# A change to a kernel

A Trainium2 kernel in raw Bass. Each change is traced through the code before it is run; then its result is given, and at the end why.

## The inputs

From the reference program:

~~~python
kernel_name = 'mk_decoder_preln_d1_seqx_r4_b7de1d'
~~~

The reference program's inputs, by name, type and shape:

~~~text
x: float32 [2, 512, 1024]
ctx_4096: float32 [2, 1024, 1024]
L0_attn_W_in: float32 [4096, 1024]
L0_attn_conv_w: float32 [2048, 4]
L0_attn_conv_b: float32 [2048]
L0_attn_Wx: float32 [96, 2048]
L0_attn_dt_ln_w: float32 [64]
L0_attn_b_ln_w: float32 [16]
L0_attn_c_ln_w: float32 [16]
L0_attn_Wdt: float32 [2048, 64]
L0_attn_dt_bias: float32 [2048]
L0_attn_A: float32 [2048, 16]
L0_attn_D_param: float32 [2048]
L0_attn_W_out: float32 [1024, 2048]
L0_xattn_x1_scale: float32 [1]
L0_xattn_x1_zp: float32 [1]
L0_xattn_x2_scale: float32 [1]
L0_xattn_x2_zp: float32 [1]
L0_ffn_w_gate: float32 [2752, 1024]
L0_ffn_w_up: float32 [2752, 1024]
L0_ffn_w_down: float32 [1024, 2752]
~~~

## The kernel

This version passes the check below. Parts that the changes do not touch are left out, as marked.

~~~python
from contextlib import ExitStack
import numpy as np
import concourse.bass as bass
from concourse import mybir
F32 = mybir.dt.float32
BF16 = mybir.dt.bfloat16
ALU = mybir.AluOpType
ACT = mybir.ActivationFunctionType
AX_X = mybir.AxisListType.X
P = 128
BATCH, L, H = 2, 512, 1024
TOK = BATCH * L
KC = H // P
TT = L // P
D, N, R, TAPS = 2048, 16, 64, 4
DC = D // P
GD = 4
GROUPS = DC // GD
# ... lines 19 to 21 left out
OC = (INTER + P - 1) // P
OLAST = INTER - (OC - 1) * P
LN_EPS, RMS_EPS = 1e-5, 1e-6
QMAX, SMIN = 127.0, 1e-8
ROUND = 12582912.0
# ... lines 27 to 32 left out
def mixer(nc, keep, x, wu, wg, chan, wxT, wdtT, lnw, woutT, u_dram, bt_dram, yT_dram, attn_dram):
    ctx = ExitStack()
    with ctx:
        def sb(name, shape, dt=F32):
            return ctx.enter_context(nc.sbuf_tensor(name, shape, dt))
        def sem(name):
            return ctx.enter_context(nc.semaphore(name))
        def group_rows(lo):
            return keep.wout[:, lo:lo + 2, :].rearrange("p a (c t) -> p (a c) t", t=L)
        xT = keep.wout[:, 0:KC, :]
        cbuf = group_rows(KC)
        ubuf = group_rows(KC + 2)
        w_ring = keep.wout[:, KC + 4:KC + 6, :]
# ... lines 46 to 48 left out
        b_row = keep.sx[:, :].rearrange("p (i t) -> p i t", i=2)
# ... lines 50 to 53 left out
        wg_buf = keep.codes_space[:, :].rearrange("p (k d) -> p k d", k=KC)
        y_out = sb("y_out", [P, 2, L])
        ident = keep.ident
# ... lines 57 to 65 left out
        stats = sb("stats", [P, 2, 6])
        mv = sb("mv", [P, TOK // P, 2])
        rstd = sb("rstd", [P, TOK // P])
# ... lines 69 to 83 left out
        bank_m = ctx.enter_context(nc.psum_tensor("bank_m", [P, 512], F32))
# ... lines 85 to 148 left out
        def gate_range(G, n):
            first = EARLY_GATE * KC if G == 0 else 0
            lo, per = (9, 3) if G == 0 else (4, 3) if G == GROUPS - 1 else (8, 5)
            return tuple(min(max(first + per * (n + d - lo), first), TT * KC) for d in (0, 1))
# ... lines 153 to 173 left out
        def _(sp):
# ... lines 175 to 230 left out
            def load_wout(lo, hi, part):
                sp.dma_start(keep.wout[:, lo:hi, :], woutT[lo:hi].rearrange("c p j -> p c j")).then_inc(wout_in[part], 16)
# ... lines 233 to 302 left out
        def _(pe):
# ... lines 304 to 313 left out
            def u_part(i, lo, hi):
                b = i // DC
                if lo == 0:
# ... lines 317 to 326 left out
                for k in range(lo, hi):
                    last = pe.matmul(u_bank(i)[:, :], w_ring[:, i % 2, k * P:k * P + P], xT[:, k, b * L:b * L + L],
                                     start=(k == 0), stop=(k == KC - 1))
                if hi == KC:
# ... lines 331 to 359 left out
            def gate_part(G, lo, hi):
                b = G // GROUPS
                for q in range(lo, hi):
# ... lines 363 to 369 left out
                    if k == 0 and t == 1:
                        if b == 0:
                            pe.wait_ge(conv_tap, 3 * (DC + (GD * (G + 1) if G else 0)))
                        elif G > GROUPS:
# ... lines 374 to 378 left out
            def turn_ud(G):
                pe.wait_ge(ud_done, G + 1)
                for t in range(TT):
                    if G >= 1:
                        pe.wait_ge(mac_done, mac(N * G - 1, t))
                    elif t == 0:
# ... lines 385 to 406 left out
            def wout_part(w, lo, hi):
                for c in range(lo, hi):
# ... lines 409 to 422 left out
            def wout_last(lo, hi):
                for c in range(lo, hi):
# ... lines 425 to 429 left out
                    elif c < KC and c % 4 == 0:
                        pe.wait_ge(wout_in[1 + c // 4], 16)
                    for half, bank in enumerate((bank_u, bank_s)):
                        last = pe.matmul(bank[:, :], yT_last[c], keep.wout[:, c, half * 512:half * 512 + 512],
                                         start=(c == KC), stop=(c == KC - 1))
                if hi == KC:
# ... lines 436 to 483 left out
        def _(act):
            def ln_evac(f):
                i, half = f // 2, f % 2
                act.wait_ge(ln_turned, f + 1)
                act.activation(xT[:, 4 * half:4 * half + 4, i * P:i * P + P],
                               turn[f % 4][:, :].rearrange("p (k t) -> p k t", k=4), ACT.Copy)\
                    .then_inc(ln_evac_act, 1)
            def conv_first(i):
# ... lines 492 to 498 left out
                act.activation(cbuf[:, i % GD, :], u_bank(i)[:, :], ACT.Identity, bias=col(C_CONVB, c),
                               scale=conv_w[:, c, TAPS - 1:TAPS]).then_inc(conv_start, 1)
# ... lines 501 to 505 left out
            def copy_proj(b):
# ... lines 507 to 510 left out
                act.activation(ssm[:, :], bank_s[0:S3, :], ACT.Copy).then_inc(projT_done, 1)
            zc = [0]
            def z_link(ins):
                zc[0] += 1
                ins.then_inc(z_step, 1)
                act.wait_ge(z_step, zc[0])
            def softplus(G, j):
# ... lines 518 to 522 left out
                act.activation(z, bank_m[:, :], ACT.Identity, bias=col(C_DTB, GD * (G % GROUPS) + j))\
# ... lines 524 to 527 left out
                z_link(act.activation(t, t, ACT.Exp, scale=-1.0))
                act.activation(t, t, ACT.Ln, bias=1.0).then_inc(soft_done, 1)
            def times_d(G):
                act.wait_ge(du_done, GD * (G + 1))
                for j in range(GD):
                    last = act.activation(ubuf[:, j, :], ubuf[:, j, :], ACT.Copy, scale=col(C_D, GD * (G % GROUPS) + j))
                last.then_inc(ud_done, 1)
            def decay(s):
# ... lines 536 to 542 left out
                for j in range(GD):
                    last = act.activation(dA[:, s % 2, j, 1:L], delta[:, G % 2, j, 1:L], ACT.Exp,
                                          scale=a_col(GD * (G % GROUPS) + j, n))
                last.then_inc(dA_done, 1)
            def init_acc(G):
                if G >= 2:
                    act.wait_ge(y_done, G - 1)
                for t in range(TT):
                    act.wait_ge(turned, bank_turn(G, 0, t))
                    act.activation(acc[:, G % 2, t, :], turn[t][:, :], ACT.Copy).then_inc(acc_init, 1)
            def gate_copy(G, t):
# ... lines 554 to 556 left out
                act.activation(gbuf[:, t, :], gate_bank[t % 2][:, :], ACT.Copy).then_inc(gate_evac, 1)
# ... lines 558 to 561 left out
            def copy_y(G, j):
# ... lines 563 to 566 left out
                act.activation(y_out[:, i % 2, :], bank_m[:, :], ACT.Copy).then_inc(y_evac, 1)
                act.wait_ge(y_evac, i + 1)
                act.sem_inc(bank_m_free, 1)
            def wout_copy(w):
# ... lines 571 to 573 left out
                for half, bank in enumerate((bank_u, bank_s)):
                    o = (o_stage if w < WOUT_BESIDE else o_last)[half]
                    act.activation(o, bank[:, :], ACT.Copy).then_inc(wout_evac, 1)
# ... lines 577 to 628 left out
        def _(pool):
            def times_b(s):
# ... lines 631 to 638 left out
                pool.tensor_tensor(hbuf[:, s % 4, :, :], du[G % 2][:, :, :],
                                   b_row[:, s % 2:s % 2 + 1, :].to_broadcast([P, GD, L]), ALU.mult)\
                    .then_inc(dbu_done, 1)
            def times_u(G, j):
# ... lines 643 to 647 left out
                pool.tensor_tensor(du[G % 2][:, j, :], delta[:, G % 2, j, :], ubuf[:, j, :], ALU.mult)\
                    .then_inc(du_done, 1)
            def gated(G):
                pool.wait_ge(mac_done, mac(N * G + N - 1, TT - 1))
                pool.wait_ge(gate_silu, G + 1)
                pool.tensor_tensor(gbuf[:, :, :], acc[:, G % 2, :, :], gbuf[:, :, :], ALU.mult).then_inc(y_done, 1)
# ... lines 654 to 659 left out
            for b in range(BATCH):
                pool.wait_ge(stat, 4 * TT * (b + 1))
                pool.tensor_tensor(rstd[:, TT * b:TT * b + TT], rstd[:, TT * b:TT * b + TT], mhalf[:, 0:TT],
# ... lines 663 to 686 left out
        def _(dve):
            def ln_stats(i):
                dve.wait_ge(x_in[i], 16)
                for half in range(2):
                    dve.bn_stats(stats[:, half, :], x_view[i][:, half * 512:half * 512 + 512]).then_inc(stat, 1)
                dve.wait_ge(stat, 4 * i + 2)
                dve.bn_aggr(mv[:, i, :], stats[:, :, :]).then_inc(stat, 1)
                dve.wait_ge(stat, 4 * i + 3)
                dve.tensor_scalar(rstd[:, i:i + 1], mv[:, i, 1:2], LN_EPS, None, ALU.add).then_inc(stat, 1)
            def ln_apply(i):
                dve.wait_ge(rstd_done, i // TT + 1)
                dve.tensor_scalar(x_view[i], x_view[i], mv[:, i, 0:1], rstd[:, i:i + 1], ALU.subtract, ALU.mult)\
# ... lines 699 to 704 left out
            def conv_rest(i):
                c = i % DC
                dve.wait_ge(conv_start, i + 1)
                for tap in range(1, TAPS):
# ... lines 709 to 711 left out
                    dve.scalar_tensor_tensor(o, u_bank(i)[:, 0:L - tap], conv_w[:, c, TAPS - 1 - tap:TAPS - tap], o,
                                             ALU.mult, ALU.add).then_inc(conv_tap, 1)
            def add_ssm(Gu):
                b = Gu // GROUPS
                dve.wait_ge(ssm_mm, Gu + 1)
                if Gu % GROUPS == 0:
                    ins = dve.tensor_copy(ssm_sum[:, :], bank_m[0:S3, :])
                else:
                    dve.wait_ge(ssm_added, Gu)
                    ins = dve.tensor_tensor(ssm_sum[:, :], bank_m[0:S3, :], ssm_sum[:, :], ALU.add)
                ins.then_inc(ssm_added, 1)
                dve.wait_ge(ssm_added, Gu + 1)
                dve.sem_inc(bank_m_free, 1)
            nc_ = [0]
            def link(ins):
                nc_[0] += 1
                ins.then_inc(norm_step, 1)
                dve.wait_ge(norm_step, nc_[0])
            def rms_norm(b):
                dve.wait_ge(proj_turned, b + 1)
                v = pn[:, b, :, :]
                link(dve.tensor_copy(v, bank_s[:, 0:TT * S3].rearrange("p (t a) -> p t a", a=S3)))
                link(dve.tensor_tensor(sq, v, v, ALU.mult))
                parts = ((0, R), (R, R + N), (R + N, S3))
                for k, (lo, hi) in enumerate(parts):
                    link(dve.tensor_reduce(rs[:, :, k:k + 1], sq[:, :, lo:hi], AX_X, ALU.add))
                link(dve.tensor_scalar(rs[:, :, 0:1], rs[:, :, 0:1], 1.0 / R, RMS_EPS, ALU.mult, ALU.add))
                dve.tensor_scalar(rs[:, :, 1:3], rs[:, :, 1:3], 1.0 / N, RMS_EPS, ALU.mult, ALU.add)\
                    .then_inc(ms_done, 1)
                dve.wait_ge(rs_done, b + 1)
                for k, (lo, hi) in enumerate(parts):
                    ins = dve.tensor_tensor(v[:, :, lo:hi], v[:, :, lo:hi],
                                            rs[:, :, k:k + 1].to_broadcast([P, TT, hi - lo]), ALU.mult)
                    link(ins)
                dve.tensor_tensor(v, v, lnw_sb[:, :].unsqueeze(1).to_broadcast([P, TT, S3]), ALU.mult)\
                    .then_inc(pn_done, 1)
            def delta_add(G, j):
# ... lines 749 to 751 left out
                dve.scalar_tensor_tensor(z, z, 0.0, soft[:, i % 2, :], ALU.max, ALU.add).then_inc(delta_done, 1)
            def scan(s):
# ... lines 754 to 756 left out
                dve.tensor_tensor_scan(h, dA[:, s % 2, :, :].rearrange("p j t -> p (j t)"), h, 0.0,
                                       ALU.mult, ALU.add).then_inc(scan_done, 1)
            def add_states(s):
                G, n = s // N, s % N
                for t in range(TT):
# ... lines 762 to 766 left out
                    a = acc[:, G % 2, t, :]
                    c = R + N + n
                    dve.scalar_tensor_tensor(a, turn[t][:, :], pn[:, G // GROUPS, t, c:c + 1], a,
                                             ALU.mult, ALU.add).then_inc(mac_done, 1)
            for i in range(TT):
                ln_stats(i)
            for i in range(TT):
                ln_apply(i)
            for i in range(TT, TOK // P):
                ln_stats(i)
            for i in range(TT):
                ln_evac(2 * i + 1)
            for i in range(2):
                conv_rest(i)
            for i in range(TT, TOK // P):
                ln_apply(i)
            for i in range(TT, TOK // P):
                ln_evac(2 * i + 1)
            for g in range(GROUPS):
                for j in range(GD):
                    if GD * g + j >= 2:
                        conv_rest(GD * g + j)
                    if g >= 1 and j == 1:
                        add_ssm(g - 1)
            add_ssm(GROUPS - 1)
            rms_norm(0)
            for j in range(GD):
                delta_add(0, j)
            for G in range(NG):
                b, g = G // GROUPS, G % GROUPS
                for n in range(N):
                    s = N * G + n
                    scan(s)
                    if s >= 1:
                        add_states(s - 1)
                    if b == 0 and 1 <= n <= GD * u_steps(G) and n % u_steps(G) == 0:
                        conv_rest(DC + GD * g + n // u_steps(G) - 1)
                    if G < GROUPS - 1 and n == 14 or G == GROUPS - 1 and n == 6:
                        add_ssm(GROUPS + g)
                    if G == GROUPS - 1 and n == 7:
                        rms_norm(1)
                    if 11 <= n < 11 + GD and G + 1 < NG:
                        delta_add(G + 1, n - 11)
# ... lines 810 to 818 stand in the diff
        def sb(name, shape, dt=F32):
            return ctx.enter_context(nc.sbuf_tensor(name, shape, dt))
        def sem(name):
            return ctx.enter_context(nc.semaphore(name))
        wout = keep.wout
        yT = sb("yT", [P, 2, DC, P])
# ... lines 825 to 831 stand in the diff
        code3 = sb("code3", [P, 2, H], BF16)
        codeT = sb("codeT", [P, 2, KC, P], BF16)
        corr = sb("corr", [P, BATCH, H])
        fix = sb("fix", [P, 2, 512])
        ones = sb("ones", [P, P], BF16)
        identb = sb("identb", [P, P], BF16)
        sc = sb("sc", [P, 16])
        stats = sb("stats2", [P, 2, 2, 6])
        mv = sb("mv2", [P, 2, NT, 2])
        rstd = sb("rstd2", [P, 2, NT])
        mhalf = sb("mhalf2", [P, 1])
        rowfix = sb("rowfix", [P, NT])
# ... lines 844 to 850 stand in the diff
                  for i in range(2)]
        bank_p = [ctx.enter_context(nc.psum_tensor(f"bank_p{i}", [P, 512], F32)) for i in range(2)]
        bank_t = ctx.enter_context(nc.psum_tensor("bank_t", [P, KC, P], BF16))
# ... lines 854 to 863 stand in the diff
        ctx_clip = sem("ctx_clip")
        ctx_code = sem("ctx_code")
        colsum = sem("colsum")
        corr_done = sem("corr_done")
        out_mm = sem("out_mm")
        a_step = sem("a_step")
        x1_done = sem("x1_done")
# ... lines 871 to 876 stand in the diff
        cross_mm = sem("cross_mm")
        c_step = sem("c_step")
        x2_done = sem("x2_done")
        rstd3_done = sem("rstd3_done")
# ... lines 881 to 886 stand in the diff
        s3_spread = sem("s3_spread")
        s3_kept = sem("s3_kept")
        block = ctx.enter_context(nc.Block())
# ... lines 890 to 902 stand in the diff
                    sp.wait_ge(ctx_code, k - 1)
                sp.dma_start(ctx_raw[:, k % 2, :], ctx_in[k * P:k * P + P, :]).then_inc(ctx_load[k % 2], 16)
            def load_yT(i):
                w = i - FIRST
                if w >= 2:
                    sp.wait_ge(out_mm, w - 1)
# ... lines 909 to 915 stand in the diff
            load_x(0)
            load_attn(0)
            load_ctx(0)
            load_ctx(1)
            load_ctx(2)
            load_ctx(3)
            load_x(1)
            load_ctx(4)
            load_attn(1)
            load_ctx(5)
            load_ctx(6)
            load_ctx(7)
            load_x(2)
            load_attn(2)
# ... lines 930 to 949 stand in the diff
                for c in range(lo, hi):
                    for i in tiles:
                        w = i - FIRST
# ... lines 953 to 959 stand in the diff
                        if c == DC - 1:
                            last.then_inc(out_mm, 1)
            def turn_code(i):
                pe.wait_ge(code_done, i + 1)
                if i >= 3:
                    pe.wait_ge(codes_kept, i - 2)
                elif i >= 1:
                    pe.wait_ge(codeT_done, i)
                for k in range(KC):
                    last = pe.transpose(bank_t[:, k, :], code[:, i % 2, k * P:k * P + P], identb[:, :])
                last.then_inc(code_turned, 1)
# ... lines 971 to 991 stand in the diff
                pe.wait_ge(code3_done, i + 1)
                if i + 2 < NT:
                    pe.wait_ge(codeT_done, i + 3)
                else:
                    pe.wait_ge(codes_kept, i)
                    pe.wait_ge(codeT_done, NT)
                if i >= 1:
                    pe.wait_ge(s3_kept, i)
# ... lines 1000 to 1018 stand in the diff
        @block.scalar
        def _(act):
# ... lines 1021 to 1027 stand in the diff
                act.wait_ge(colsum, b + 1)
                for half in range(2):
# ... lines 1030 to 1038 stand in the diff
                    act.wait_ge(cross_mm, i - 1)
# ... lines 1040 to 1048 stand in the diff
                        context_affine(4 * CTX_AT.index(i) + k)
# ... lines 1050 to 1058 stand in the diff
                        context_affine(4 * CTX_AT.index(i) + k)
        @block.gpsimd
        def _(pool):
            def rsqrt(i, which, ready, value, done):
                pool.wait_ge(ready, value)
                r = rstd[:, which, i:i + 1]
                pool.tensor_tensor(r, r, mhalf[:, :], ALU.pow).then_inc(done, 1)
            pool.memset(identb[:, :], 0.0).then_inc(made, 1)
            pool.wait_ge(made, 1)
            pool.affine_select(out=identb[:, :], in_=identb[:, :], compare_op=ALU.not_equal, fill=1.0, base=0,
                               pattern=[[-1, P]], channel_multiplier=1).then_inc(made, 1)
            pool.memset(mhalf[:, :], -0.5).then_inc(made, 1)
            pool.memset(ones[:, :], 1.0).then_inc(made, 1)
            pool.wait_ge(made, 4)
            for i in range(NT + 3):
                if i < NT:
                    rsqrt(i, 0, a_step, 4 * (i + 1), rstd_done)
                if 2 <= i < NT + 2:
                    rsqrt(i - 2, 1, c_step, 4 * (i - 1), rstd3_done)
        @block.vector
        def _(dve):
            nlink = [0]
            def link(ins):
                nlink[0] += 1
                ins.then_inc(scal_step, 1)
                dve.wait_ge(scal_step, nlink[0])
            def context_code(k):
                dve.wait_ge(ctx_affine, k + 1)
                dve.tensor_scalar(ctx_raw[:, k % 2, :], ctx_raw[:, k % 2, :], 0.0, 255.0, ALU.max, ALU.min)\
                    .then_inc(ctx_clip, 1)
                dve.wait_ge(ctx_clip, k + 1)
                dve.tensor_scalar(ctx_q[:, k // KC, k % KC, :], ctx_raw[:, k % 2, :], ROUND, -(ROUND + CENTRE), ALU.add, ALU.add)\
# ... lines 1091 to 1111 stand in the diff
                statistics(i, 0, a_step, 4 * i)
# ... lines 1113 to 1166 stand in the diff
            link(dve.reciprocal(c_(INV2), c_(S2)))
            link(dve.tensor_tensor(c_(S12), c_(S1), c_(S2), ALU.mult))
            link(dve.tensor_scalar(sc[:, R1:R1 + 1], c_(Z1), -CENTRE, None, ALU.add))
            link(dve.tensor_scalar(sc[:, R2:R2 + 1], c_(Z2), -CENTRE, None, ALU.add))
            link(dve.tensor_scalar(sc[:, NR1:NR2 + 1], sc[:, R1:R2 + 1], -1.0, None, ALU.mult))
            link(dve.tensor_scalar(c_(KRR), c_(R1), c_(R2), float(H), ALU.mult, ALU.mult))
            for i in range(NT + 3):
                if i == 1:
                    for k in range(4):
                        context_code(4 + k)
                if 1 <= i <= NT:
                    stage_b_first(i - 1)
                if i < NT:
                    stage_a(i)
                if 1 <= i <= NT:
                    stage_b(i - 1)
                if i >= 3:
# ... lines 1184 to 1189 stand in the diff
def feed_forward(nc, keep, w_gate, w_up, w_down, x2_dram, out):
    NT = TOK // P
    JT = H // P
    PIECES = ((0, 8), (8, 16), (16, OC))
    NP = len(PIECES)
    ctx = ExitStack()
    with ctx:
        def sb(name, shape, dt=F32):
            return ctx.enter_context(nc.sbuf_tensor(name, shape, dt))
        def sem(name):
            return ctx.enter_context(nc.semaphore(name))
        def rows(c):
            return OLAST if c == OC - 1 else P
        hid = sb("hid", [P, OC, TOK])
        wdT = keep.wout[:, 0:OC // 2, :].rearrange("p c j -> p (c j)").bitcast(BF16)\
            .rearrange("p (c j) -> p c j", j=H)
        raw = keep.wout[:, OC // 2:OC // 2 + 4, :].rearrange("p (i m) j -> p i m j", m=2)
        raw_d = sb("raw_d", [P, INTER])
        wT = sb("wT", [P, 2, 2, KC, P], BF16)
        gs = sb("gs", [P, 2, L])
        us = sb("us", [P, 2, L])
        peak = keep.wout[:, OC // 2 + 4, :]
        am = sb("am", [P, 2, OC])
        sw = sb("sw", [P, 2, OC])
        iw = sb("iw", [P, 2, OC])
        amd = sb("amd", [P, JT])
        sd = sb("sd", [P, JT])
        isd = sb("isd", [P, JT])
        amh = sb("amh", [P, NT])
        sh = sb("sh", [P, NT])
        ih = sb("ih", [P, NT])
        rnd = sb("rnd", [P, 2])
        q0 = sb("q0", [P, BATCH, L], BF16)
        sd_row = gs[:, :, :].rearrange("p a t -> p (a t)")
        ih_row = raw[:, 0, 0, :]
        x2t = [raw[:, 1, 0, :], raw[:, 1, 1, :]]
        res = [raw_d[:, 0:H], raw_d[:, H:2 * H]]
        def q_of(c, b):
            if c == 0:
                return q0[:, b, :]
            return hid[:, c - 1, b * L:b * L + L // 2].bitcast(BF16)
        bank = [ctx.enter_context(nc.psum_tensor(f"bank{i}", [P, 512], F32)) for i in range(8)]
        bank_gate, bank_up, bank_t = bank[0:2], bank[2:4], bank[4:8]
        w_load = [[sem(f"w_load{i}{m}") for m in range(2)] for i in range(2)]
# ... lines 1234 to 1272 left out
        for c in range(OC):
            for key in [("w", c, m) for m in range(2)] + [("d", t, m) for t, m in wd_at[c]]:
                lo, hi = (0, KC) if key[0] == "w" else PIECES[key[2]]
                of[key] = []
                for f in range(lo, hi, 4):
                    of[key].append(len(uses))
                    uses.append((key, f, min(4, hi - f)))
# ... lines 1280 to 1286 left out
        def copy_out(eng, u, emit, done):
            (kind, a, m), f, k = uses[u]
            src = bank_t[u % 4]
            eng.wait_ge(block_turned, u + 1)
            if kind == "w":
# ... lines 1292 to 1294 left out
                ins = emit(wT[:, a % 2, m, f:f + k, 0:r], src[:, 0:k * P].rearrange("p (k r) -> p k r", r=P)[:, :, 0:r])
            elif f + k < OC:
                ins = emit(wdT[:, f:f + k, a * P:a * P + P], src[:, 0:k * P].rearrange("p (k r) -> p k r", r=P))
            else:
                emit(wdT[:, f:f + k - 1, a * P:a * P + P], src[:, 0:(k - 1) * P].rearrange("p (k r) -> p k r", r=P))
                ins = emit(wdT[0:OLAST, OC - 1, a * P:a * P + P], src[0:OLAST, (k - 1) * P:k * P], OLAST)
            ins.then_inc(done, 1)
        @block.sync
        def _(sp):
# ... lines 1304 to 1312 left out
            def load_x2(i):
                if i >= 2:
                    sp.wait_ge(res_done, 2 * (i - 1))
                sp.dma_start(x2t[i % 2], x2_dram[i * P:i * P + P, :]).then_inc(x2_load[i % 2], 16)
# ... lines 1317 to 1331 left out
            for i in range(NT):
                store(i)
                if i + 2 < NT:
                    load_x2(i + 2)
            for i in range(2):
                sp.wait_ge(out_stored[i], 16 * (NT // 2))
        @block.tensor
        def _(pe):
            def turn(key):
                kind, a, m = key
                pe.wait_ge(w_code if kind == "w" else wd_code, (2 * a if kind == "w" else NP * a) + m + 1)
                for u in of[key]:
# ... lines 1344 to 1346 left out
                    for n in range(k):
                        if kind == "w":
                            r = rows(a)
                            last = pe.transpose(bank_t[u % 4][:, n * P:n * P + r],
                                                raw[0:r, a % 2, m, (f + n) * P:(f + n + 1) * P], keep.ident[0:r, 0:r])
                        else:
                            r = rows(f + n)
                            last = pe.transpose(bank_t[u % 4][0:r, n * P:n * P + P],
                                                raw_d[:, (f + n) * P:(f + n) * P + r], keep.ident[:, :])
                    last.then_inc(block_turned, 1)
            def products(c):
# ... lines 1358 to 1361 left out
                for b in range(BATCH):
                    for m, (banks, free, done) in enumerate(((bank_gate, gate_scaled, gate_mm), (bank_up, up_scaled, up_mm))):
                        if c >= 1:
                            pe.wait_ge(free, 2 * (c - 1) + b + 1)
                        for k in range(KC):
                            last = pe.matmul(banks[b][0:r, :], wT[:, c % 2, m, k, 0:r], keep.codes[:, k, b * L:b * L + L],
# ... lines 1368 to 1382 left out
            for i in range(JT):
                last = pe.matmul(bank[i // 4][:, (i % 4) * P:(i % 4) * P + P], sd[:, i:i + 1].to_broadcast([P, P]),
                                 keep.ident[:, :], start=True, stop=True)
            last.then_inc(sd_spread, 1)
            pe.wait_ge(peak_done, 2 * OC)
            for i in range(NT):
                last = pe.transpose(bank_t[i // 4][:, (i % 4) * P:(i % 4) * P + P], peak[:, i * P:i * P + P], keep.ident[:, :])
            last.then_inc(peak_turned, 1)
            pe.wait_ge(sh_step, 4)
            for i in range(NT):
                last = pe.matmul(bank_t[2 + i // 4][:, (i % 4) * P:(i % 4) * P + P], ih[:, i:i + 1].to_broadcast([P, P]),
                                 keep.ident[:, :], start=True, stop=True)
# ... lines 1395 to 1417 left out
        def _(act):
            def without_round(o, i, r=P):
                return act.activation(o, i, ACT.Identity, bias=rnd[0:r, 1:2])
            def codes(c):
                r = rows(c)
                act.wait_ge(w_inv, c + 1)
                for m in range(2):
                    v = raw[0:r, c % 2, m, :]
                    act.activation(v, v, ACT.Identity, bias=rnd[0:r, 0:1], scale=iw[0:r, m, c:c + 1]).then_inc(w_code, 1)
            def codes_d(t, m):
                act.wait_ge(wd_step, 3 * (t + 1))
                v = raw_d[:, PIECES[m][0] * P:min(PIECES[m][1] * P, INTER)]
                act.activation(v, v, ACT.Identity, bias=rnd[:, 0:1], scale=isd[:, t:t + 1]).then_inc(wd_code, 1)
# ... lines 1431 to 1439 left out
            codes(0)
            for t, m in wd_at[0]:
                codes_d(t, m)
            for c in range(OC + 2):
# ... lines 1444 to 1451 left out
                if c + 1 < OC:
                    codes(c + 1)
# ... lines 1454 to 1461 left out
            for i in range(2):
                act.activation(sd_row[:, i * 512:i * 512 + 512], bank[i][:, :], ACT.Copy).then_inc(sd_kept, 1)
            act.wait_ge(ih_spread, 1)
            for i in range(2):
                act.activation(ih_row[:, i * 512:i * 512 + 512], bank_t[2 + i][:, :], ACT.Copy).then_inc(ih_kept, 1)
        @block.gpsimd
        def _(pool):
            def multiply(c, b):
# ... lines 1470 to 1472 left out
                pool.tensor_tensor(hid[0:r, c, b * L:b * L + L], gs[0:r, b, :], us[0:r, b, :], ALU.mult).then_inc(hid_done, 1)
# ... lines 1474 to 1478 left out
            for c in range(OC):
                r = rows(c)
                v = hid[0:r, c, L:2 * L]
                pool.tensor_tensor(v, v, ih_row[0:r, L:2 * L], ALU.mult).then_inc(q_scaled[1], 1)
        @block.vector
        def _(dve):
            def without_round(o, i, r=P):
                return dve.tensor_scalar(o, i, -ROUND, None, ALU.add)
            def scales(c):
                r = rows(c)
                for m in range(2):
                    dve.wait_ge(w_load[c % 2][m], 16 * (c // 2 + 1))
                    dve.tensor_reduce(am[0:r, m, c:c + 1], raw[0:r, c % 2, m, :], AX_X, ALU.max,
                                      apply_absolute_value=True).then_inc(w_max, 1)
                dve.wait_ge(w_max, 2 * (c + 1))
                dve.tensor_scalar(sw[0:r, :, c:c + 1], am[0:r, :, c:c + 1], 1.0 / QMAX, SMIN, ALU.mult, ALU.max)\
# ... lines 1495 to 1497 left out
            def scales_d(t):
                dve.wait_ge(wd_load, 16 * (t + 1))
                dve.tensor_reduce(amd[:, t:t + 1], raw_d[:, :], AX_X, ALU.max, apply_absolute_value=True).then_inc(wd_step, 1)
                dve.wait_ge(wd_step, 3 * t + 1)
                dve.tensor_scalar(sd[:, t:t + 1], amd[:, t:t + 1], 1.0 / QMAX, SMIN, ALU.mult, ALU.max).then_inc(wd_step, 1)
                dve.wait_ge(wd_step, 3 * t + 2)
                dve.reciprocal(isd[:, t:t + 1], sd[:, t:t + 1]).then_inc(wd_step, 1)
            def scale_products(c, b):
                r = rows(c)
                sx = keep.sx[0:r, b * L:b * L + L]
# ... lines 1508 to 1511 left out
                dve.scalar_tensor_tensor(gs[0:r, b, :], bank_gate[b][0:r, :], sw[0:r, 0, c:c + 1], sx, ALU.mult, ALU.mult)\
                    .then_inc(gate_scaled, 1)
                dve.wait_ge(up_mm, 2 * c + b + 1)
                dve.scalar_tensor_tensor(us[0:r, b, :], bank_up[b][0:r, :], sw[0:r, 1, c:c + 1], sx, ALU.mult, ALU.mult)\
# ... lines 1516 to 1523 left out
            dve.memset(rnd[:, 0:1], ROUND).then_inc(const, 1)
            dve.memset(rnd[:, 1:2], -ROUND).then_inc(const, 1)
# ... lines 1526 to 1548 left out
            for i in range(2):
                dve.tensor_reduce(amh[:, 4 * i:4 * i + 4], bank_t[i][:, :].rearrange("p (t c) -> p t c", c=P), AX_X, ALU.max)\
                    .then_inc(sh_step, 1)
            dve.wait_ge(sh_step, 2)
            dve.tensor_scalar(sh[:, :], amh[:, :], 1.0 / QMAX, SMIN, ALU.mult, ALU.max).then_inc(sh_step, 1)
# ... lines 1554 to 1556 left out
            for c in range(OC):
                r = rows(c)
                v = hid[0:r, c, 0:L]
                dve.tensor_tensor(v, v, ih_row[0:r, 0:L], ALU.mult).then_inc(q_scaled[0], 1)
                for b in range(BATCH):
# ... lines 1562 to 1564 left out
                    dve.tensor_scalar(q_of(c, b)[0:r, :], hid[0:r, c, b * L:b * L + L], ROUND, -ROUND, ALU.add, ALU.add)\
                        .then_inc(q_done[b], 1)
            dve.wait_ge(sd_kept, 2)
            for i in range(NT):
                for half in range(2):
                    k = 2 * i + half
                    cols = slice(half * 512, half * 512 + 512)
# ... lines 1572 to 1576 left out
                    o = res[i % 2][:, cols]
                    dve.scalar_tensor_tensor(o, bank[k % 8][:, :], sh[:, i:i + 1], sd_row[:, cols], ALU.mult, ALU.mult)\
                        .then_inc(res_scaled, 1)
                    dve.wait_ge(res_scaled, k + 1)
                    dve.tensor_tensor(o, o, x2t[i % 2][:, cols], ALU.add).then_inc(res_done, 1)
class Keep:
    def __init__(self, wout, codes_space, sx, ident):
        self.wout = wout
        self.codes_space = codes_space
        self.codes = codes_space[:, :].bitcast(BF16).rearrange("p (k t) -> p k t", k=KC)
        self.sx = sx
        self.ident = ident
def program(nc, x, wu, wg, chan, wxT, wdtT, lnw, woutT, context, scales, w_gate, w_up, w_down, out):
# ... lines 1590 to 1594 left out
    attn_dram = scratch("attn_scratch", (L, H))
    x2_dram = scratch("x2_scratch", (TOK, H))
    with nc.sbuf_tensor("wout", [P, DC, H], F32) as wout, nc.sbuf_tensor("codes", [P, KC * TOK // 2], F32) as codes, \
            nc.sbuf_tensor("sx", [P, TOK], F32) as sx, nc.sbuf_tensor("ident", [P, P], F32) as ident:
        keep = Keep(wout, codes, sx, ident)
        mixer(nc, keep, x, wu, wg, chan, wxT, wdtT, lnw, woutT, u_dram, bt_dram, yT_dram, attn_dram)
        attend(nc, keep, x, yT_dram, attn_dram, context, scales, x2_dram)
        feed_forward(nc, keep, w_gate, w_up, w_down, x2_dram, out)
def laid_out(inputs):
# ... lines 1604 to 1608 left out
    return {
        "x": f(a["x"].reshape(TOK, H)),
# ... lines 1611 to 1616 left out
        "woutT": f(m["W_out"].T.reshape(DC, P, H)),
        "context": f(a["ctx_4096"].reshape(BATCH * H, H)),
# ... lines 1619 to 1623 left out
def kernel(**inputs):
# ... lines 1625 to 1630 left out
    out = nc.dram_tensor("out", (TOK, H), F32, kind="ExternalOutput").ap()
    program(nc, out=out, **args)
    r = run_bass_kernel_spmd(nc, [{"in_" + k: v for k, v in arrays.items()}], core_ids=[0])
    return r.results[0]["out"].reshape(BATCH, L, H)
~~~

## The check

Each version is built for the chip and then run in the instruction-level simulator with its race detector on. The run must end, and the outputs must be finite and agree with the reference within bounds. A version can fail by a data race, a semaphore race, a deadlock, NaN or inf, wrong values, a read of memory that it has not written, or a refusal by the build. The simulator fills memory that was never written with NaN and refuses most reads of bytes that still belong to an earlier tile. The race detector takes semaphore waits and drains, with what follows from them, as order. Queue order serves between TensorE's matmuls and transposes, except in the row-tile case below; on another engine it does not order a compute instruction's write after an earlier compute instruction's read, whatever the distance. It also counts as data races, when nothing orders them, two engines on one PSUM bank and 32-partition quadrant, reads included; two matmuls from different row tiles of one tiling mode into one bank and quadrant; and two Pool instructions in which different Q7 cores both read or both write the same 16 partitions, the cores being counted from each operand's start partition. A wait on an engine's compute instruction covers its earlier compute instructions. Most reads of SBUF or PSUM bytes last written under another tensor's name are refused, padding included.

## Change 1, to the kernel above

~~~diff
--- before.py
+++ after.py
@@ -810,9 +810,10 @@
             add_states(STEPS - 1)
 def attend(nc, keep, x, yT_dram, attn_dram, ctx_in, scales, x2_dram):
     FIRST = TT
-    ORDER = (0, 1, 2, 4, 5, 3, 6, 7)
     NT = TOK // P
-    JOINT = (0, 4, 8, 12, DC)
+    BESIDE = [[((TT, TT + 1), DC // 4 * i, DC // 4 * (i + 1))] for i in range(4)]
+    BESIDE += [[((TT + 2,), 0, 8)], [((TT + 2,), 8, DC), ((TT + 3,), 0, 4)], [((TT + 3,), 4, DC)]]
+    XR = 5
     CTX_AT = (0, 1, 2, 3)
     ctx = ExitStack()
     with ctx:
@@ -825,7 +826,7 @@
         ctx_raw = sb("ctx_raw", [P, 2, H])
         ctx_q = sb("ctx_q", [P, BATCH, KC, H], BF16)
         attn = sb("attn", [P, H])
-        xr = sb("xr", [P, 4, H])
+        xr = sb("xr", [P, XR, H])
         xn = sb("xn", [P, 2, H])
         xn3 = sb("xn3", [P, 2, H])
         code = sb("code", [P, 2, H], BF16)
@@ -844,7 +845,7 @@
         amax = sb("amax", [P, NT])
         s3 = sb("s3", [P, NT])
         inv3 = sb("inv3", [P, NT])
-        S1, Z1, S2, Z2, INV1, INV2, S12, R1, R2, NR1, NR2, KRR = range(12)
+        S1, Z1, S2, Z2, INV1, INV2, S12, R1, R2, NR1, NR2, KRR, ROUND_COL = range(13)
         def c_(k):
             return sc[:, k:k + 1]
         bank_o = [[ctx.enter_context(nc.psum_tensor(f"bank_o{i}{half}", [P, 512], F32)) for half in range(2)]
@@ -854,10 +855,10 @@
         bank_b = ctx.enter_context(nc.psum_tensor("bank_b", [P, 512], F32))
         scal_in = sem("scal_in")
         ctx_load = [sem(f"ctx_load{i}") for i in range(2)]
-        x_load = [sem(f"x_load{i}") for i in range(4)]
+        x_load = [sem(f"x_load{i}") for i in range(XR)]
         attn_load = sem("attn_load")
         yT_load = [sem(f"yT_load{i}") for i in range(2)]
-        x2_stored = [sem(f"x2_stored{i}") for i in range(4)]
+        x2_stored = [sem(f"x2_stored{i}") for i in range(XR)]
         made = sem("made")
         scal_step = sem("scal_step")
         ctx_affine = sem("ctx_affine")
@@ -871,6 +872,7 @@
         rstd_done = sem("rstd2_done")
         b_step = sem("b_step")
         affine1 = sem("affine1")
+        affine3 = sem("affine3")
         code_done = sem("code_done")
         code_turned = sem("code_turned")
         codeT_done = sem("codeT_done")
@@ -881,6 +883,8 @@
         d_step = sem("d_step")
         d_step2 = sem("d_step2")
         c_step2 = sem("c_step2")
+        rowsum_mm = sem("rowsum_mm")
+        rowfix_done = sem("rowfix_done")
         code3_done = sem("code3_done")
         code3_turned = sem("code3_turned")
         codes_kept = sem("codes_kept")
@@ -890,13 +894,13 @@
         @block.sync
         def _(sp):
             def load_x(i):
-                if i >= 4:
-                    sp.wait_ge(x2_stored[i % 4], 16)
-                    sp.wait_ge(d_step, 3 * (i - 3))
-                sp.dma_start(xr[:, i % 4, :], x[ORDER[i] * P:ORDER[i] * P + P, :]).then_inc(x_load[i % 4], 16)
+                if i >= XR:
+                    sp.wait_ge(x2_stored[i % XR], 16)
+                    sp.wait_ge(d_step, i - XR + 1)
+                sp.dma_start(xr[:, i % XR, :], x[i * P:i * P + P, :]).then_inc(x_load[i % XR], 16)
             def load_attn(tile):
                 if tile >= 1:
-                    sp.wait_ge(x1_done, ORDER.index(tile - 1) + 1)
+                    sp.wait_ge(x1_done, tile)
                 sp.dma_start(attn[:, :], attn_dram[tile * P:tile * P + P, :]).then_inc(attn_load, 16)
             def load_ctx(k):
                 if k >= 2:
@@ -909,7 +913,7 @@
                 sp.dma_start(yT[:, w % 2, :, :], yT_dram[i // TT, i % TT]).then_inc(yT_load[w % 2], 16)
             def store_x2(i):
                 sp.wait_ge(x2_done, 2 * (i + 1))
-                sp.dma_start(x2_dram[ORDER[i] * P:ORDER[i] * P + P, :], xr[:, i % 4, :]).then_inc(x2_stored[i % 4], 16)
+                sp.dma_start(x2_dram[i * P:i * P + P, :], xr[:, i % XR, :]).then_inc(x2_stored[i % XR], 16)
             sp.dma_start(sc[:, 0:4], scales.to_broadcast([P, 4])).then_inc(scal_in, 16)
             load_yT(FIRST)
             load_yT(FIRST + 1)
@@ -930,20 +934,20 @@
             load_x(3)
             for k in range(8, 14):
                 load_ctx(k)
+            load_x(4)
+            load_attn(3)
             store_x2(0)
             load_yT(FIRST + 2)
             load_yT(FIRST + 3)
             load_ctx(14)
             load_ctx(15)
             store_x2(1)
-            load_x(4)
-            load_attn(3)
             for i in range(2, NT):
+                if 3 + i < NT:
+                    load_x(3 + i)
                 store_x2(i)
-                if i + 3 < NT:
-                    load_x(i + 3)
-            for i in range(4):
-                sp.wait_ge(x2_stored[i], 16 * (NT // 4))
+            for i in range(XR):
+                sp.wait_ge(x2_stored[i], 16 * ((NT - 1 - i) // XR + 1))
         @block.tensor
         def _(pe):
             def project(tiles, lo, hi):
@@ -953,7 +957,7 @@
                         if c == 0:
                             pe.wait_ge(yT_load[w % 2], 16 * (w // 2 + 1))
                             if w >= 2:
-                                pe.wait_ge(x1_done, ORDER.index(i - 2) + 1)
+                                pe.wait_ge(x1_done, i - 1)
                         for half in range(2):
                             last = pe.matmul(bank_o[w % 2][half][:, :], yT[:, w % 2, c, :],
                                              wout[:, c, half * 512:half * 512 + 512], start=(c == 0), stop=(c == DC - 1))
@@ -971,21 +975,30 @@
             def column_sums(b):
                 pe.wait_ge(ctx_code, KC * (b + 1))
                 if b >= 1:
-                    pe.wait_ge(x2_done, 2 * ORDER.index(TT))
+                    pe.wait_ge(x2_done, 2 * TT)
                 for half in range(2):
                     for k in range(KC):
                         last = pe.matmul(bank_p[half][:, :], ones[:, :], ctx_q[:, b, k, half * 512:half * 512 + 512],
                                          start=(k == 0), stop=(k == KC - 1))
                 last.then_inc(colsum, 1)
+            def row_sums(i):
+                pe.wait_ge(codeT_done, i + 1)
+                if i >= 1:
+                    pe.wait_ge(rowfix_done, i)
+                if i >= 3:
+                    pe.wait_ge(s3_kept, i - 2)
+                for k in range(KC):
+                    last = pe.matmul(bank_b[:, 0:1], codeT[:, i % 2, k, :], ones[:, 0:1], start=(k == 0), stop=(k == KC - 1))
+                last.then_inc(rowsum_mm, 1)
             def cross(i):
                 pe.wait_ge(codeT_done, i + 1)
-                if ORDER[i] % TT == 0:
-                    pe.wait_ge(corr_done, 2 * (ORDER[i] // TT + 1))
+                if i % TT == 0:
+                    pe.wait_ge(corr_done, 2 * (i // TT + 1))
                 else:
                     pe.wait_ge(x2_done, 2 * i)
                 for half in range(2):
                     for k in range(KC):
-                        last = pe.matmul(bank_p[half][:, :], codeT[:, i % 2, k, :], ctx_q[:, ORDER[i] // TT, k, half * 512:half * 512 + 512],
+                        last = pe.matmul(bank_p[half][:, :], codeT[:, i % 2, k, :], ctx_q[:, i // TT, k, half * 512:half * 512 + 512],
                                          start=(k == 0), stop=(k == KC - 1))
                 last.then_inc(cross_mm, 1)
             def turn_code3(i):
@@ -1000,19 +1013,20 @@
                 for k in range(KC):
                     last = pe.transpose(bank_t[:, k, :], code3[:, i % 2, k * P:k * P + P], identb[:, :])
                 last.then_inc(code3_turned, 1)
+                pe.wait_ge(rowfix_done, min(i + 3, NT))
                 pe.matmul(bank_b[:, 0:P], s3[:, i:i + 1].to_broadcast([P, P]), keep.ident[:, :],
                           start=True, stop=True).then_inc(s3_spread, 1)
             pe.wait_ge(made, 4)
             for i in range(NT + 3):
-                if i < 4:
-                    project((FIRST, FIRST + 1), *JOINT[i:i + 2])
-                elif i < 6:
-                    project((i + 2,), 0, DC)
+                if i < len(BESIDE):
+                    for tiles, lo, hi in BESIDE[i]:
+                        project(tiles, lo, hi)
                 if 1 <= i <= NT:
                     turn_code(i - 1)
                 if 1 <= i <= NT:
-                    if ORDER[i - 1] % TT == 0:
-                        column_sums(ORDER[i - 1] // TT)
+                    if (i - 1) % TT == 0:
+                        column_sums((i - 1) // TT)
+                    row_sums(i - 1)
                     cross(i - 1)
                 if i >= 3:
                     turn_code3(i - 3)
@@ -1021,7 +1035,7 @@
             def context_affine(k):
                 act.wait_ge(ctx_load[k % 2], 16 * (k // 2 + 1))
                 if k == 0:
-                    act.wait_ge(scal_step, 7)
+                    act.wait_ge(scal_step, 8)
                 act.activation(ctx_raw[:, k % 2, :], ctx_raw[:, k % 2, :], ACT.Identity, bias=c_(Z2), scale=c_(INV2))\
                     .then_inc(ctx_affine, 1)
             def correction(b):
@@ -1030,9 +1044,16 @@
                     act.activation(corr[:, b, half * 512:half * 512 + 512], bank_p[half][:, :], ACT.Identity,
                                    bias=c_(KRR), scale=c_(NR1)).then_inc(corr_done, 1)
             def affine(i):
-                act.wait_ge(b_step, 3 * i + 1)
+                act.wait_ge(b_step, 2 * i + 1)
                 act.activation(xn[:, i % 2, :], xn[:, i % 2, :], ACT.Identity, bias=c_(Z1), scale=c_(INV1))\
                     .then_inc(affine1, 1)
+            def row_fix(i):
+                act.wait_ge(rowsum_mm, i + 1)
+                act.activation(rowfix[:, i:i + 1], bank_b[:, 0:1], ACT.Copy, scale=c_(NR2)).then_inc(rowfix_done, 1)
+            def affine3_of(i):
+                act.wait_ge(d_step2, 3 * i + 3)
+                act.activation(xn3[:, i % 2, :], xn3[:, i % 2, :], ACT.Identity, bias=c_(ROUND_COL), scale=inv3[:, i:i + 1])\
+                    .then_inc(affine3, 1)
             def copy_codeT(i):
                 act.wait_ge(code_turned, i + 1)
                 if i >= 2:
@@ -1040,9 +1061,9 @@
                 act.activation(codeT[:, i % 2, :, :], bank_t[:, :, :], ACT.Copy).then_inc(codeT_done, 1)
             def keep_codes(i):
                 act.wait_ge(code3_turned, i + 1)
-                act.activation(keep.codes[:, :, ORDER[i] * P:ORDER[i] * P + P], bank_t[:, :, :], ACT.Copy).then_inc(codes_kept, 1)
+                act.activation(keep.codes[:, :, i * P:i * P + P], bank_t[:, :, :], ACT.Copy).then_inc(codes_kept, 1)
                 act.wait_ge(s3_spread, i + 1)
-                act.activation(keep.sx[:, ORDER[i] * P:ORDER[i] * P + P], bank_b[:, 0:P], ACT.Copy).then_inc(s3_kept, 1)
+                act.activation(keep.sx[:, i * P:i * P + P], bank_b[:, 0:P], ACT.Copy).then_inc(s3_kept, 1)
             for i in range(NT + 3):
                 if i in CTX_AT[:2]:
                     for k in range(4):
@@ -1050,9 +1071,11 @@
                 if 1 <= i <= NT:
                     affine(i - 1)
                     copy_codeT(i - 1)
-                    if ORDER[i - 1] % TT == 0:
-                        correction(ORDER[i - 1] // TT)
+                    row_fix(i - 1)
+                    if (i - 1) % TT == 0:
+                        correction((i - 1) // TT)
                 if i >= 3:
+                    affine3_of(i - 3)
                     keep_codes(i - 3)
                 if i in CTX_AT[2:]:
                     for k in range(4):
@@ -1091,21 +1114,21 @@
                     .then_inc(ctx_code, 1)
             def statistics(i, which, step, base):
                 for half in range(2):
-                    dve.bn_stats(stats[:, which, half, :], xr[:, i % 4, half * 512:half * 512 + 512]).then_inc(step, 1)
+                    dve.bn_stats(stats[:, which, half, :], xr[:, i % XR, half * 512:half * 512 + 512]).then_inc(step, 1)
                 dve.wait_ge(step, base + 2)
                 dve.bn_aggr(mv[:, which, i, :], stats[:, which, :, :]).then_inc(step, 1)
                 dve.wait_ge(step, base + 3)
                 dve.tensor_scalar(rstd[:, which, i:i + 1], mv[:, which, i, 1:2], LN_EPS, None, ALU.add).then_inc(step, 1)
             def stage_a(i):
-                dve.wait_ge(x_load[i % 4], 16 * (i // 4 + 1))
-                tile = ORDER[i]
+                dve.wait_ge(x_load[i % XR], 16 * (i // XR + 1))
+                tile = i
                 if tile < FIRST:
                     dve.wait_ge(attn_load, 16 * (tile + 1))
-                    ins = dve.tensor_tensor(xr[:, i % 4, :], xr[:, i % 4, :], attn[:, :], ALU.add)
+                    ins = dve.tensor_tensor(xr[:, i % XR, :], xr[:, i % XR, :], attn[:, :], ALU.add)
                 else:
                     dve.wait_ge(out_mm, tile - FIRST + 1)
                     for half in range(2):
-                        o = xr[:, i % 4, half * 512:half * 512 + 512]
+                        o = xr[:, i % XR, half * 512:half * 512 + 512]
                         ins = dve.tensor_tensor(o, bank_o[(tile - FIRST) % 2][half][:, :], o, ALU.add)
                 ins.then_inc(x1_done, 1)
                 dve.wait_ge(x1_done, i + 1)
@@ -1113,54 +1136,48 @@
             def stage_b_first(i):
                 dve.wait_ge(rstd_done, i + 1)
                 v = xn[:, i % 2, :]
-                dve.tensor_scalar(v, xr[:, i % 4, :], mv[:, 0, i, 0:1], rstd[:, 0, i:i + 1], ALU.subtract, ALU.mult)\
+                dve.tensor_scalar(v, xr[:, i % XR, :], mv[:, 0, i, 0:1], rstd[:, 0, i:i + 1], ALU.subtract, ALU.mult)\
                     .then_inc(b_step, 1)
             def stage_b(i):
                 v = xn[:, i % 2, :]
                 dve.wait_ge(affine1, i + 1)
                 dve.tensor_scalar(v, v, 0.0, 255.0, ALU.max, ALU.min).then_inc(b_step, 1)
-                dve.wait_ge(b_step, 3 * i + 2)
+                dve.wait_ge(b_step, 2 * i + 2)
                 if i >= 2:
                     dve.wait_ge(code_turned, i - 1)
                 dve.tensor_scalar(code[:, i % 2, :], v, ROUND, -(ROUND + CENTRE), ALU.add, ALU.add)\
                     .then_inc(code_done, 1)
-                dve.wait_ge(code_done, i + 1)
-                dve.tensor_reduce(rowfix[:, i:i + 1], code[:, i % 2, :], AX_X, ALU.add).then_inc(b_step, 1)
             def stage_c(i):
-                dve.wait_ge(b_step, 3 * i + 3)
-                dve.tensor_scalar(rowfix[:, i:i + 1], rowfix[:, i:i + 1], c_(NR2), None, ALU.mult).then_inc(c_step2, 1)
                 dve.wait_ge(cross_mm, i + 1)
-                dve.wait_ge(corr_done, 2 * (ORDER[i] // TT + 1))
-                dve.wait_ge(c_step2, 3 * i + 1)
+                dve.wait_ge(corr_done, 2 * (i // TT + 1))
+                dve.wait_ge(rowfix_done, i + 1)
                 for half in range(2):
                     cols = slice(half * 512, half * 512 + 512)
                     t = fix[:, half, :]
-                    dve.scalar_tensor_tensor(t, bank_p[half][:, :], rowfix[:, i:i + 1], corr[:, ORDER[i] // TT, cols], ALU.add, ALU.add)\
+                    dve.scalar_tensor_tensor(t, bank_p[half][:, :], rowfix[:, i:i + 1], corr[:, i // TT, cols], ALU.add, ALU.add)\
                         .then_inc(c_step2, 1)
-                    dve.wait_ge(c_step2, 3 * i + 2 + half)
-                    dve.scalar_tensor_tensor(xr[:, i % 4, cols], t, c_(S12), xr[:, i % 4, cols], ALU.mult, ALU.add)\
+                    dve.wait_ge(c_step2, 2 * i + 1 + half)
+                    dve.scalar_tensor_tensor(xr[:, i % XR, cols], t, c_(S12), xr[:, i % XR, cols], ALU.mult, ALU.add)\
                         .then_inc(x2_done, 1)
                 dve.wait_ge(x2_done, 2 * (i + 1))
                 statistics(i, 1, c_step, 4 * i)
             def stage_d(i):
                 dve.wait_ge(rstd3_done, i + 1)
                 v = xn3[:, i % 2, :]
-                dve.tensor_scalar(v, xr[:, i % 4, :], mv[:, 1, i, 0:1], rstd[:, 1, i:i + 1], ALU.subtract, ALU.mult)\
+                dve.tensor_scalar(v, xr[:, i % XR, :], mv[:, 1, i, 0:1], rstd[:, 1, i:i + 1], ALU.subtract, ALU.mult)\
                     .then_inc(d_step, 1)
-                dve.wait_ge(d_step, 3 * i + 1)
+                dve.wait_ge(d_step, i + 1)
                 dve.tensor_reduce(amax[:, i:i + 1], v, AX_X, ALU.max, apply_absolute_value=True).then_inc(d_step2, 1)
                 dve.wait_ge(d_step2, 3 * i + 1)
                 dve.tensor_scalar(s3[:, i:i + 1], amax[:, i:i + 1], 1.0 / QMAX, SMIN, ALU.mult, ALU.max).then_inc(d_step2, 1)
                 dve.wait_ge(d_step2, 3 * i + 2)
                 dve.reciprocal(inv3[:, i:i + 1], s3[:, i:i + 1]).then_inc(d_step2, 1)
-                dve.wait_ge(d_step2, 3 * i + 3)
-                dve.tensor_scalar(v, v, inv3[:, i:i + 1], ROUND, ALU.mult, ALU.add).then_inc(d_step, 1)
-                dve.wait_ge(d_step, 3 * i + 2)
+            def stage_d_last(i):
+                dve.wait_ge(affine3, i + 1)
                 if i >= 2:
                     dve.wait_ge(code3_turned, i - 1)
-                dve.tensor_scalar(code3[:, i % 2, :], v, -ROUND, QMAX, ALU.add, ALU.min).then_inc(code3_done, 1)
-                dve.wait_ge(code3_done, i + 1)
-                dve.sem_inc(d_step, 1)
+                dve.tensor_scalar(code3[:, i % 2, :], xn3[:, i % 2, :], -ROUND, QMAX, ALU.add, ALU.min).then_inc(code3_done, 1)
+            link(dve.memset(c_(ROUND_COL), ROUND))
             dve.wait_ge(scal_in, 16)
             dve.wait_ge(made, 4)
             link(dve.reciprocal(c_(INV1), c_(S1)))
@@ -1184,6 +1201,8 @@
                     stage_d(i - 3)
                 if 2 <= i < NT + 2:
                     stage_c(i - 2)
+                if i >= 3:
+                    stage_d_last(i - 3)
                 if i != 1 and i in CTX_AT:
                     for k in range(4):
                         context_code(4 * CTX_AT.index(i) + k)
~~~

### Trace

1. The diff, hunk by hunk.
- Constants: `ORDER` and `JOINT` go; `BESIDE` (7 entries) and `XR = 5` come.
- `xr` grows to 5 slots; `x_load` and `x2_stored` get 5 semaphores each.
- `ROUND_COL` is column 12 of `sc`.
- New semaphores: `affine3`, `rowsum_mm`, `rowfix_done`.
- SP: natural tile order, slots `i % XR`, `d_step` counted once per tile, `load_x(4)` and `load_attn(3)` moved earlier, new final waits.
- PE: `project` thresholds, `column_sums`, new `row_sums` into `bank_b[:, 0:1]`, `cross`, a `rowfix_done` wait in `turn_code3`.
- ACT: `scal_step` 8, `b_step` 2i+1, new `row_fix` and `affine3_of`.
- DVE: the row sum leaves; `b_step` and `c_step2` become 2 per tile; `stage_d` is split, with `stage_d_last` after `stage_c`; a memset leads the setup.

2. Space, in bytes per partition. Kept: 65536 + 16384 + 4096 + 512 = 86528. Attend: yT 16384, ctx_raw 8192, ctx_q 32768, attn 4096, xr 20480, xn and xn3 16384, code, code3 and codeT 12288, corr 8192, fix 4096, ones and identb 512, small tensors 484, together 123876. The total is 210404. The Trainium skill's SBUF page leaves about 208 KiB, 212992. The margin is about 2,400, and rounding the small tensors to 32 bytes adds only 28. PSUM is 4 + 2 + 1 + 1 = 8 banks.

3. Setup. Thirteen names meet `range(13)`, and `sc` has 16 columns. The links are memset 1, INV1 2, INV2 3, S12 4, R1 5, R2 6, NR1/NR2 7, KRR 8. `act.wait_ge(scal_step, 8)` in `context_affine(0)` precedes every ACT use of NR2, KRR and ROUND_COL. The scale DMA writes columns 0 to 3 only, disjoint from the memset.

4. Is `row_sums` legal and right? The stationary operand is `codeT[:, i % 2, k, :]` (bf16, channels by tokens), the moving operand `ones[:, 0:1]`, the output [128,1] fp32. Eight matmuls add the integer codes over 1024 channels, exact in fp32. `row_fix` scales by NR2, the old DVE product. `ones` is covered by `made` 4. A Copy activation with a column scale already appears in `times_d`.

5. Can `bank_b` collide? Row_sums(i) runs at PE trip i+1. The latest spread then is turn_code3(i-3), and `s3_kept >= i-2` covers its ACT read; i=3 needs 1, from keep_codes(0) in trip 3. Turn_code3(j) runs at trip j+3, behind row_sums(j+2), and waits `rowfix_done >= j+3`; j=5, 6 and 7 wait 8. Consecutive row sums wait `rowfix_done >= i`. No group stays open across another's `start`.

6. Codes and `codeT`. `copy_codeT` from i=2 waits `cross_mm >= i-1`. Cross(i-2) follows row_sums(i-2) on PE, so the added read is covered. `bank_t` keeps its alternation: turn_code(i) waits `codes_kept >= i-2`, matching turn_code3(i-3) of the trip before.

7. The removed `dve.wait_ge(code_done, i + 1)` also protected `xn`. What orders stage_b_first(i) after the read in stage_b(i-2)? Stage_b(i-1) waits `affine1 >= i`. ACT issues affine(i-1) after copy_codeT(i-2), which waited `code_turned >= i-1`, and PE waited `code_done >= i-1` for that. For i=2: stage_b(1) waits affine1 2, behind code_turned 1, behind code_done 1. The chain holds up to i=7.

8. The wait on `code3_done` is gone too. Stage_d(i) rewrites `xn3[:, i % 2, :]`, last read by stage_d_last(i-2). Stage_d_last(i-1) lies between them and waits `affine3 >= i`. ACT issues affine3_of(i-1) after keep_codes(i-2), which waited `code3_turned >= i-1`, hence PE's `code3_done >= i-1`. For i=2 that is affine3 2, code3_turned 1, code3_done 1; for i=7 it is 7, 6, 6. In between, ACT's in-place write waits `d_step2` 3i+3, after the max read and the reciprocal, and DVE reads after `affine3` i+1.

9. `xr` reuse. Load_x(5) waits `x2_stored[0]` 16 and `d_step` 1, the last DVE read of tile 0; load_x(7) waits slot 2's store and d_step 3. Stage_c's write follows the read of stage_b_first(i), because stage_b waited `b_step` 2i+2. Final waits: slots 0, 1, 2 get 32 and slots 3, 4 get 16, matching stores 0/5, 1/6, 2/7, 3, 4.

10. Counts. `c_step2` is 2i+1 after half 0 and 2i+2 after half 1, as waited. The `fix` reuse is covered by `x2_done` 2(i+1). `d_step` is i+1. Affine waits 2i+1, incremented by stage_b_first.

11. Projection. In trips 0 to 3, tiles 4 and 5 take chunks 0..15 and `out_mm` reaches 2. Trip 4 starts tile 6 after `x1_done` 5, stage_a(4)'s read of bank_o[0]. Trip 5 finishes tile 6 (out_mm 3) and starts tile 7 after x1_done 6; trip 6 finishes it (4). Stage_a(6) and stage_a(7) wait 3 and 4. Split groups own their banks throughout.

12. Could SP stall the others? Load_attn(3) needs x1_done 3, and load_ctx(13) before it needs ctx_code 12, both from DVE trip 2. Stage_a(3) follows in trip 3. Store_x2(0) needs x2_done 2, from trip 2. Load_yT(6) and (7) need out_mm 1 and 2, at the start of PE trip 3. Load_ctx(14) and (15) need ctx_code 13 and 14, inside DVE trip 3's last calls. Load_x(5) then follows x2_done 4 and d_step 1; load_x(6) follows x2_done 6 (trip 4), load_x(7) x2_done 8 (trip 5). Each precedes its stage_a.

13. Is there a cycle at trip 5? Column_sums(1) waits ctx_code 16 and x2_done 8, from stage_c(3) in DVE trip 5. Before it, DVE needs affine1 5 (first on ACT), x5, out_mm 2 and cross_mm 4. Stage_d(2) does not wait for ACT. Stage_d_last(2), which needs ACT past correction(1), stands after stage_c(3). So PE proceeds to row_sums(4), ACT to row_fix(4), correction(1) and affine3_of(2). In trip 1, column_sums(0) needs ctx_code 8, at the head of DVE's trip. In the last trip, stage_d(7), affine3_of(7), stage_d_last(7) and turn_code3(7) form a straight chain.

14. Values. `inv3 * v + ROUND` moves to ACT, where the Trainium skill's ScalarE page describes a single-rounding multiply-add. Feed-forward's `codes` uses the same form. A rare half-way code may shift by one, which is small. Tile order does not alter any result.

15. Weighing. No printed line leaves a fault. The riskiest new access is the rewrite of `xn3` with `code3_done` no longer awaited on DVE; `dve.wait_ge(affine3, i + 1)` in stage_d_last closes it through keep_codes and PE. Next is the shared `bank_b`, closed by `pe.wait_ge(rowfix_done, min(i + 3, NT))` and the `s3_kept` wait. The forecast is a pass.

Verdict before the run: it passes the check (chance of passing: 89 in 100).

### Result

The version passed the check.

## Why change 1 passed

A near version failed with a data race:

~~~text
PsumBankConflict: PSUM bank conflict (core 0): DVE READ(bank_b) and the earlier PE WRITE(bank_b) both use PSUM bank 7, partitions 0-31, and nothing orders them: the earlier instruction is PE instruction #3558 and engine DVE is only synchronized with PE instructions through #3549.
Prior Instruction I-9826 :  PE Matmult out=[dt.float32@bank_b_set:[[512, 128], [1, 128]]] in=[dt.float32@ident_set:[[128, 128], [1, 128]], dt.float32@s3_set+5:[[8, 128], [0, 128]]] start_tensor_calc=True stop_tensor_calc=True tile_size=(128, 128) tile_position=(0, 0)  update:S[s3_spread]++1
[cut]
~~~

From that version to this one (the hunks that bear on the fault; one other is left out):

~~~diff
--- before.py
+++ after.py
@@ -981,4 +982,13 @@
                                          start=(k == 0), stop=(k == KC - 1))
                 last.then_inc(colsum, 1)
+            def row_sums(i):
+                pe.wait_ge(codeT_done, i + 1)
+                if i >= 1:
+                    pe.wait_ge(rowfix_done, i)
+                if i >= 3:
+                    pe.wait_ge(s3_kept, i - 2)
+                for k in range(KC):
+                    last = pe.matmul(bank_b[:, 0:1], codeT[:, i % 2, k, :], ones[:, 0:1], start=(k == 0), stop=(k == KC - 1))
+                last.then_inc(rowsum_mm, 1)
             def cross(i):
                 pe.wait_ge(codeT_done, i + 1)
@@ -991,8 +1001,4 @@
                         last = pe.matmul(bank_p[half][:, :], codeT[:, i % 2, k, :], ctx_q[:, i // TT, k, half * 512:half * 512 + 512],
                                          start=(k == 0), stop=(k == KC - 1))
-                if i >= 1:
-                    pe.wait_ge(rowfix_done, i)
-                for k in range(KC):
-                    last = pe.matmul(bank_b[:, P:P + 1], codeT[:, i % 2, k, :], ones[:, 0:1], start=(k == 0), stop=(k == KC - 1))
                 last.then_inc(cross_mm, 1)
             def turn_code3(i):
@@ -1008,4 +1014,5 @@
                     last = pe.transpose(bank_t[:, k, :], code3[:, i % 2, k * P:k * P + P], identb[:, :])
                 last.then_inc(code3_turned, 1)
+                pe.wait_ge(rowfix_done, min(i + 3, NT))
                 pe.matmul(bank_b[:, 0:P], s3[:, i:i + 1].to_broadcast([P, P]), keep.ident[:, :],
                           start=True, stop=True).then_inc(s3_spread, 1)
@@ -1020,4 +1027,5 @@
                     if (i - 1) % TT == 0:
                         column_sums((i - 1) // TT)
+                    row_sums(i - 1)
                     cross(i - 1)
                 if i >= 3:
@@ -1040,4 +1048,7 @@
                 act.activation(xn[:, i % 2, :], xn[:, i % 2, :], ACT.Identity, bias=c_(Z1), scale=c_(INV1))\
                     .then_inc(affine1, 1)
+            def row_fix(i):
+                act.wait_ge(rowsum_mm, i + 1)
+                act.activation(rowfix[:, i:i + 1], bank_b[:, 0:1], ACT.Copy, scale=c_(NR2)).then_inc(rowfix_done, 1)
             def affine3_of(i):
                 act.wait_ge(d_step2, 3 * i + 3)
@@ -1061,4 +1072,5 @@
                     affine(i - 1)
                     copy_codeT(i - 1)
+                    row_fix(i - 1)
                     if (i - 1) % TT == 0:
                         correction((i - 1) // TT)
@@ -1138,5 +1150,4 @@
             def stage_c(i):
                 dve.wait_ge(cross_mm, i + 1)
-                dve.tensor_scalar(rowfix[:, i:i + 1], bank_b[:, P:P + 1], c_(NR2), None, ALU.mult).then_inc(rowfix_done, 1)
                 dve.wait_ge(corr_done, 2 * (i // TT + 1))
                 dve.wait_ge(rowfix_done, i + 1)
~~~

`bank_b` holds both the row sums and the `s3` spread, so every read needs order against both kinds of PE write, whatever the columns. The checker's rule is two engines on one bank and quadrant. The PSUM page of the Trainium skill confirms it for the chip, disjoint columns included.

Here `pe.wait_ge(rowfix_done, min(i + 3, NT))` holds the spread until ACT has read row sum i+2. `pe.wait_ge(s3_kept, i - 2)` holds the next row sum until the last spread is copied.

The near version read `bank_b[:, P:P + 1]` on DVE in `stage_c`, after `cross_mm` only, and `turn_code3` had no `rowfix_done` wait. The message names the spread of `s3_set+5`, PE #3558, with DVE synchronized through #3549. Eight transposes and the spread follow `cross(7)`, which makes #3549 its last matmul, so the read is likely that of `stage_c(7)`. For `stage_c(6)`, `stage_b(7)` waited on `affine1`, behind `keep_codes(4)` and its `s3_spread` wait. The last such trip has no `stage_b`, so nothing covered the spread.

The trace in hindsight. The forecast was right. Step 5 decided it: row_sums(i) against turn_code3(i-3) through `s3_kept`, and turn_code3(j) against the ACT read through `rowfix_done` j+3, capped at 8. Both recount correctly; the near version lacked these lines and also `row_fix` on ACT, which here reads `bank_b` behind `rowsum_mm`.

The space total 210404, the eight links, and the `xn` and `xn3` chains of steps 7 and 8 recount as written. The pass settles for the checker the doubts over the removed `code_done` and `code3_done` waits and over a cycle at trip 5. Step 15 ranked `xn3` above `bank_b`; the near run shows `bank_b` was the place that had broken. No step rests on left-out lines.

To carry over. When a small result is put into spare columns of a PSUM bank that another step uses, check each engine's read against every PE write to that bank in both directions, and recheck the last trips, where waits that ordered it by chance are no longer issued.
